# A change to a kernel

A Trainium2 kernel in Tile for eight cores. Each change is traced through the code before it is run; then its result is given, and at the end why.

## The inputs

From the reference program:

~~~python
kernel_name = 'mk_sandwich_d1_jaxref_r4_2a57c9'
_drawn_inputs = setup_float32
def setup_float32(seed: int=0):
    np.random.seed(seed)
    _w = jnp.asarray
    def _L0_attn_setup():
        import math
        import jax, jax.numpy as jnp
        import numpy as np
        NUM_HEAD = 16
        BLOCK_SIZE = 512
        def get_slopes(n):
            def pow2(n):
                start = 2 ** (-2 ** (-(math.log2(n) - 3)))
                return [start * start ** i for i in range(n)]
            if math.log2(n).is_integer():
                return pow2(n)
            c = 2 ** math.floor(math.log2(n))
            return pow2(c) + get_slopes(2 * c)[0::2][:n - c]
        key = jax.random.key(0)
        ks = jax.random.split(key, 5)
        B, T, C = (4, 512, 256)
        x = jax.random.normal(ks[0], (B, T, C), dtype=jnp.float32)
        Wq = 0.02 * jax.random.normal(ks[1], (C, C), dtype=jnp.float32)
        Wk = 0.02 * jax.random.normal(ks[2], (C, C), dtype=jnp.float32)
        Wv = 0.02 * jax.random.normal(ks[3], (C, C), dtype=jnp.float32)
        Wo = 0.02 * jax.random.normal(ks[4], (C, C), dtype=jnp.float32)
        return {'x': x, 'Wq': Wq, 'Wk': Wk, 'Wv': Wv, 'Wo': Wo}
    _L0_attn_in = _L0_attn_setup()
    def _L0_ffn_setup():
        import jax, jax.numpy as jnp
        import numpy as np
        B, S, H, I, E, TOP_K = (1, 512, 256, 512, 8, 2)
        key = jax.random.key(0)
        ks = jax.random.split(key, 6)
        x = jax.random.normal(ks[0], (B, S, H), dtype=jnp.float32)
        Wr = jax.random.normal(ks[1], (H, E), dtype=jnp.float32) * (1.0 / np.sqrt(H))
        br = jnp.zeros((E,), dtype=jnp.float32)
        W1 = jax.random.normal(ks[2], (E, H, I), dtype=jnp.float32) * (1.0 / np.sqrt(H))
        W3 = jax.random.normal(ks[3], (E, H, I), dtype=jnp.float32) * (1.0 / np.sqrt(H))
        W2 = jax.random.normal(ks[4], (E, I, H), dtype=jnp.float32) * (1.0 / np.sqrt(I))
        return {'x': x, 'Wr': Wr, 'br': br, 'W1': W1, 'W3': W3, 'W2': W2}
    _L0_ffn_in = _L0_ffn_setup()
    _d = {'L0_attn_x': _L0_attn_in['x'], 'L0_attn_Wq': _L0_attn_in['Wq'], 'L0_attn_Wk': _L0_attn_in['Wk'], 'L0_attn_Wv': _L0_attn_in['Wv'], 'L0_attn_Wo': _L0_attn_in['Wo'], 'L0_ffn_Wr': _L0_ffn_in['Wr'], 'L0_ffn_br': _L0_ffn_in['br'], 'L0_ffn_W1': _L0_ffn_in['W1'], 'L0_ffn_W3': _L0_ffn_in['W3'], 'L0_ffn_W2': _L0_ffn_in['W2']}
    _x0 = _d['L0_attn_x']
    _d['L0_attn_x'] = jax.random.normal(jax.random.fold_in(jax.random.key(0), 1), (1, 4096, 256), dtype=_x0.dtype)
    del _x0
    return _d
def setup_float32(seed=0):
    import zlib
    import numpy as np
    out = dict(_drawn_inputs(seed))
    spreads = {'L0_ffn_br': (0.0, 0.1)}
    factors = {}
    for name, (base, spread) in spreads.items():
        noise = np.random.default_rng([zlib.crc32(name.encode()), seed]).standard_normal(out[name].shape)
        drawn = base * np.exp(spread * noise) if base else spread * noise
        out[name] = jnp.asarray(drawn.astype(out[name].dtype))
    for name, factor in factors.items():
        out[name] = (out[name] * factor).astype(out[name].dtype)
    return out
def setup_inputs():
    return {k: jnp.asarray(v).astype(jnp.bfloat16) for k, v in setup_float32(0).items()}
~~~

## The kernel

This version passes the check below.

~~~python
import math
import ml_dtypes
import numpy as np
import concourse.bass as bass
from concourse import mybir
F32 = mybir.dt.float32
F16 = mybir.dt.float16
BF16 = mybir.dt.bfloat16
U32 = mybir.dt.uint32
ALU = mybir.AluOpType
ACTF = mybir.ActivationFunctionType
AX = mybir.AxisListType
NH, HD, T, C, E, I = 16, 16, 4096, 256, 8, 512
NQ = T // 8
SLOPES = [2.0 ** (-0.5 * (h + 1)) for h in range(NH)]
VS = 1.0 / 16.0
BMAX = 2.0
WIN = 2 * BMAX + 12.0
VG = 4 * 4 * (HD + 1)
VF = VG + 8
CF = C + 8
ORDER = (1, 0, 3, 2)
WAFTER = 6
BUDGET = 1
KR = 28
def input_shard_spec():
    return {}
def _pieces(v):
    out = []
    v = np.asarray(v, np.float64)
    for _ in range(3):
        p = v.astype(np.float32).astype(ml_dtypes.bfloat16)
        out.append(p)
        v = v - p.astype(np.float64)
    return out
def _tables():
    j = np.arange(T)
    jl = j % 64
    jh = j - jl
    kb = np.ones((12, T), ml_dtypes.bfloat16)
    for i in range(3):
        kb[3 + 2 * i] = jh
        kb[4 + 2 * i] = jl
    qb = np.zeros((4, 9, 4, NQ), ml_dtypes.bfloat16)
    t = np.arange(NQ)
    for g in range(4):
        for hq in range(4):
            s = SLOPES[4 * g + hq]
            for i, p in enumerate(_pieces(-s * 8 * t)):
                qb[hq, i, g] = p
            for i, p in enumerate(_pieces(s)):
                qb[hq, 3 + 2 * i, g] = p
                qb[hq, 4 + 2 * i, g] = p
    mask = np.zeros((8, 128, 128), ml_dtypes.bfloat16)
    sel = np.zeros((128, 16), ml_dtypes.bfloat16)
    p = np.arange(128)
    for hq in range(4):
        for u in range(16):
            sel[32 * hq + u, u] = 1
            for c in range(8):
                mask[c, 32 * hq + u] = np.where(p > 8 * u + c, -1e30, 0.0)
    cen = np.eye(C) - 1.0 / C
    blk = np.zeros((128, 32), ml_dtypes.bfloat16)
    for hq in range(4):
        blk[32 * hq : 32 * hq + 32, 8 * hq : 8 * hq + 8] = 1
    far = (np.arange(1024)[None, :] - 8 * p[:, None]).astype(np.float16)
    return kb, qb, mask, sel, cen.astype(ml_dtypes.bfloat16), blk, far
def _pieces_of(a, h, windowed):
    n = NQ
    if windowed:
        n = 16 + math.ceil(WIN / SLOPES[h] / 8)
    bins, cur, used = [], [], 0
    for kc in range(8 * a + 8):
        q0 = max(0, 16 * kc - 128 * a)
        q1 = min(128, 16 * kc + n - 128 * a)
        while q1 > q0:
            room = 512 - used
            if room == 0 or (kc >= 8 * a and q0 == 16 * kc - 128 * a and room < 16):
                bins.append((h, cur, used))
                cur, used = [], 0
                continue
            w = min(room, q1 - q0)
            cur.append((kc, q0, q0 + w, used))
            used += w
            q0 += w
    bins.append((h, cur, used))
    return bins
def _slots(a, windowed):
    slots, rest = [], {r: [] for r in range(4)}
    def pair(todo):
        used = []
        while True:
            left = sorted((r for r in todo if todo[r]), key=lambda r: (-len(todo[r]), r))
            if len(left) < 2:
                break
            fresh = [r for r in left if r not in used]
            two = fresh[:2] if len(fresh) >= 2 else left[:2]
            slots.append([todo[r].pop(0) for r in two])
            used = two if len(fresh) >= 2 and not used else []
    for g in (3, 2, 1, 0):
        todo = {r: [] for r in range(4)}
        for r in range(4):
            for h, cur, used in _pieces_of(a, 4 * g + r, windowed):
                (todo if used >= 480 else rest)[r].append(([(h, cur)], used))
        pair(todo)
        for r in range(4):
            rest[r] += todo[r]
    for r in range(4):
        banks = []
        for heads, used in sorted(rest[r], key=lambda b: -b[1]):
            k = next((k for k in range(len(banks)) if banks[k][1] + used <= 512), None)
            if k is None:
                banks.append((heads, used))
            else:
                more, off = banks[k]
                more = more + [(h, [(kc, q0, q1, o + off) for kc, q0, q1, o in cur]) for h, cur in heads]
                banks[k] = (more, off + used)
        rest[r] = banks
    pair(rest)
    slots += [[one] for r in range(4) for one in rest[r]]
    return slots
def _runs(starts):
    out, i = [], 0
    while i < len(starts):
        if i + 1 == len(starts):
            out.append((starts[i], 16, 1))
            break
        step, k = starts[i + 1] - starts[i], 2
        while i + k < len(starts) and starts[i + k] - starts[i + k - 1] == step:
            k += 1
        out.append((starts[i], step, k))
        i += k
    return out
def kernel(tc, ins, outs):
    nc = tc.nc
    x, wq, wk, wv, wo = (ins["L0_attn_" + n] for n in ("x", "Wq", "Wk", "Wv", "Wo"))
    wr, br, w1, w3, w2 = (ins["L0_ffn_" + n] for n in ("Wr", "br", "W1", "W3", "W2"))
    out = outs[0]
    groups = [list(range(8))]
    kb_np, qb_np, mask_np, sel_np, cen_np, blk_np, far_np = _tables()
    kb_d = nc.inline_tensor(kb_np, name="kbias")
    qb_d = nc.inline_tensor(qb_np, name="qbias")
    mask_d = nc.inline_tensor(mask_np, name="cmask")
    sel_d = nc.inline_tensor(sel_np, name="csel")
    cen_d = nc.inline_tensor(cen_np, name="ccen")
    blk_d = nc.inline_tensor(blk_np, name="cblk")
    far_d = nc.inline_tensor(far_np, name="cfar")
    idb_d = nc.inline_tensor(np.eye(128).astype(ml_dtypes.bfloat16), name="idb")
    id16_d = nc.inline_tensor(np.eye(128, dtype=np.float16), name="id16")
    id32_d = nc.inline_tensor(np.eye(128, dtype=np.float32), name="id32")
    iota_d = nc.inline_tensor(np.tile(np.arange(8, dtype=np.float32), (128, 1)), name="iota8")
    core_d = nc.inline_tensor(np.broadcast_to(np.arange(8, dtype=np.float32)[:, None, None], (8, 128, 1)).copy(), name="corec")
    pid = nc.sync.partition_id()
    from contextlib import ExitStack
    with ExitStack() as st:
        st.enter_context(tc.manual_schedule(engines={mybir.EngineType.PE, mybir.EngineType.Activation, mybir.EngineType.DVE}))
        cst = st.enter_context(tc.sbuf_pool(name="cst", bufs=1))
        wkp = st.enter_context(tc.sbuf_pool(name="wkp", bufs=3))
        pp = st.enter_context(tc.sbuf_pool(name="pp", bufs=6))
        early = ExitStack()
        stp = early.enter_context(tc.sbuf_pool(name="stp", bufs=1))
        sps = st.enter_context(tc.psum_pool(name="sps", bufs=2))
        ops = st.enter_context(tc.psum_pool(name="ops", bufs=1))
        gps = st.enter_context(tc.psum_pool(name="gps", bufs=2))
        def misc(shape, dt):
            return gps.tile(shape, dt, name="gu", tag="gu")
        xf = x[:, :, :].rearrange("o t d -> (o t) d")
        xk = stp.tile([128, 4, C], BF16, name="xk")
        xq = cst.tile([128, 4, C], BF16, name="xq")
        nc.sync.dma_start(
            out=xk[:], in_=xf.rearrange("(r i p) d -> r p i d", r=8, i=4)[bass.ds(pid, 1)].rearrange("o p i d -> (o p) i d")
        )
        wk_s = stp.tile([128, 2, C], BF16, name="wk_s")
        wv_s = stp.tile([128, 2, C], BF16, name="wv_s")
        wq_s = stp.tile([128, 2, C], BF16, name="wq_s")
        wo_s = cst.tile([128, 2, C], BF16, name="wo_s")
        cen = stp.tile([128, 2, C], BF16, name="cen")
        idb = cst.tile([128, 128], BF16, name="idbs")
        id16 = cst.tile([128, 128], F16, name="id16s")
        id32 = cst.tile([128, 128], F32, name="id32s")
        nc.scalar.dma_start(out=wk_s[:], in_=wk[:, :].rearrange("(k p) m -> p k m", p=128))
        nc.scalar.dma_start(out=cen[:], in_=cen_d[:, :].rearrange("(k p) m -> p k m", p=128))
        nc.scalar.dma_start(out=idb[:], in_=idb_d[:, :])
        nc.gpsimd.dma_start(out=wq_s[:], in_=wq[:, :].rearrange("(k p) m -> p k m", p=128))
        nc.gpsimd.dma_start(out=wv_s[:], in_=wv[:, :].rearrange("(k p) m -> p k m", p=128))
        nc.sync.dma_start(
            out=xq[:], in_=xf.rearrange("(a p r) d -> r p a d", a=4, p=128)[bass.ds(pid, 1)].rearrange("o p a d -> (o p) a d")
        )
        blk = stp.tile([128, 32], BF16, name="blk")
        warm = cst.tile([1, 8], F32, name="warm")
        nc.vector.memset(warm[:], 0.0)
        nc.scalar.activation(warm[:], warm[:], ACTF.Exp)
        kall = cst.tile([128, 4, T], BF16, name="kall")
        vall = cst.tile([128, 4, 8, VF], F16, name="vall")
        qb = stp.tile([128, 4, NQ], BF16, name="qb")
        mhalf = cst.tile([128, 8], F32, name="mhalf")
        nc.gpsimd.memset(mhalf[:], -0.5)
        nc.gpsimd.memset(qb[:], 0.0)
        for hq in range(4):
            nc.sync.dma_start(out=kall[32 * hq + 16 : 32 * hq + 28, 3, :], in_=kb_d[:, :])
        def key_bias(hq):
            nc.sync.dma_start(
                out=kall[32 * hq + 16 : 32 * hq + 28, 0:3, :], in_=kb_d[:, :].unsqueeze(1).to_broadcast([12, 3, T])
            )
        key_bias(0)
        key_bias(1)
        for hq in range(4):
            nc.sync.dma_start(out=qb[32 * hq + 16 : 32 * hq + 25, :, :], in_=qb_d[hq])
        key_bias(2)
        key_bias(3)
        sel = cst.tile([128, 16], BF16, name="sel")
        nc.sync.dma_start(out=sel[:], in_=sel_d[:, :])
        mask = cst.tile([128, 128], BF16, name="mask")
        nc.sync.dma_start(out=mask[:], in_=mask_d[bass.ds(pid, 1), :, :].rearrange("o p u -> (o p) u"))
        core = cst.tile([128, 1], F32, name="core")
        nc.sync.dma_start(out=core[:], in_=core_d[bass.ds(pid, 1), :, :].rearrange("o p u -> (o p) u"))
        nc.sync.dma_start(out=blk[:], in_=blk_d[:, :])
        nc.sync.dma_start(out=wo_s[:], in_=wo[:, :].rearrange("(k p) m -> p k m", p=128))
        nc.sync.dma_start(out=id32[:], in_=id32_d[:, :])
        nc.sync.dma_start(out=id16[:], in_=id16_d[:, :])
        iota8 = cst.tile([128, 8], F32, name="iota8s")
        nc.sync.dma_start(out=iota8[:], in_=iota_d[:, :])
        wr_s = cst.tile([128, 2, E], BF16, name="wr_s")
        nc.sync.dma_start(out=wr_s[:], in_=wr[:, :].rearrange("(k p) m -> p k m", p=128))
        br_s = cst.tile([128, E], BF16, name="br_s")
        nc.sync.dma_start(out=br_s[:], in_=br.rearrange("(o e) -> o e", o=1).to_broadcast([128, E]))
        w1_s = cst.tile([128, E, 2, I], BF16, name="w1_s")
        w3_s = cst.tile([128, E, 2, I], BF16, name="w3_s")
        w2_s = cst.tile([128, E, 4, C], BF16, name="w2_s")
        one16 = cst.tile([1, 512], F16, name="one16")
        ones1 = cst.tile([128, 1], F16, name="ones1")
        wkp_s = stp.tile([128, 2, NH, 32], F16, name="wkp_s")
        wqp_s = stp.tile([128, 2, NH, 32], F16, name="wqp_s")
        wvp_s = stp.tile([128, 2, C], F16, name="wvp_s")
        nc.vector.memset(wkp_s[:], 0.0)
        nc.vector.memset(wqp_s[:], 0.0)
        nc.vector.memset(one16[:], 0.0)
        nc.vector.memset(ones1[:], 1.0)
        vloc = stp.tile([128, 4, VF], F16, name="vloc")
        nc.gpsimd.memset(vloc[:], 1.0)
        vl4 = vloc[:, :, 0:VG].rearrange("p g (i h d) -> p g i h d", i=4, h=4)
        va = vall[:, :, :, 0:VG].rearrange("p g r (i h d) -> p g r i h d", i=4, h=4)
        def centred(w, dst, padded):
            ps = sps.tile([128, 2, 512], F32, name="sp", tag="sp")
            for mb in range(2):
                for k in range(2):
                    nc.tensor.matmul(ps[:, mb, 0:C], lhsT=cen[:, k, 128 * mb : 128 * mb + 128], rhs=w[:, k, :], start=k == 0, stop=k == 1)
            if padded:
                nc.scalar.mul(dst[:, :, :, 0:HD], ps[:, :, 0:C].rearrange("p k (h d) -> p k h d", h=NH), 16.0)
            else:
                nc.scalar.mul(dst[:], ps[:, :, 0:C], 16.0)
        def rstd(mv, eps, name, n=1):
            ve = wkp.tile([128, n], F32, name="ve", tag="ve")
            nc.vector.tensor_scalar_add(ve[:], mv[:, :, 1], eps)
            r = wkp.tile([128, n], F32, name="rs", tag="rs")
            nc.gpsimd.tensor_tensor(r[:], ve[:], mhalf[:, 0:n], ALU.pow)
            return r
        def turn(xt, name):
            xT = stp.tile([128, 2, NQ], BF16, name="xT" + name)
            for k in range(2):
                tp = misc([128, NQ], BF16)
                for i in range(4):
                    nc.tensor.transpose(tp[:, 128 * i : 128 * i + 128], xt[:, i, 128 * k : 128 * k + 128], idb[:])
                nc.scalar.copy(xT[:, k, :], tp[:])
            return xT
        def stats(xt, mv):
            s6 = wkp.tile([128, 4, 6], F32, name="s64", tag="s64")
            for i in range(4):
                nc.vector.bn_stats(s6[:, i, :], xt[:, i, :])
            for i in range(4):
                nc.vector.bn_aggr(mv[:, i, :], s6[:, i, :])
        def halves(r, name):
            hl = wkp.tile([128, 2, 4], BF16, name="hl" + name)
            nc.vector.tensor_copy(hl[:, 0, :], r[:])
            nc.vector.tensor_tensor(hl[:, 1, :], r[:], hl[:, 0, :], ALU.subtract)
            return hl
        def along(hl, rb):
            for i in range(4):
                for u in range(2):
                    nc.tensor.matmul(
                        rb[:, 128 * i : 128 * i + 128], lhsT=hl[:, u, i : i + 1].to_broadcast([128, 128]), rhs=idb[:],
                        start=u == 0, stop=u == 1,
                    )
        def proj_mm(w, xT, g, ps):
            for k in range(2):
                nc.tensor.matmul(ps, lhsT=w[:, k, 4 * g : 4 * g + 4, :], rhs=xT[:, k, :], start=k == 0, stop=k == 1)
        def scale(dst, ps, sc, rb):
            nc.vector.scalar_tensor_tensor(dst, ps, sc, rb[:], ALU.mult, ALU.mult)
        def norm2(sq, g, ps):
            nc.tensor.matmul(ps[32 * g : 32 * g + 32, :], lhsT=blk[:], rhs=sq[:], start=True, stop=True, tile_position=(0, 32 * g))
        kloc = stp.tile([128, 4, NQ], BF16, name="kloc")
        qraw = stp.tile([128, 4, NQ], BF16, name="qraw")
        qh = cst.tile([128, 4, NQ], BF16, name="qh")
        mvk = wkp.tile([128, 4, 2], F32, name="mvk")
        mvq = wkp.tile([128, 4, 2], F32, name="mvq")
        heat = misc([128, 512], F32)
        for _ in range(4):
            nc.tensor.matmul(
                heat[:], lhsT=wkp_s[:, 0, 0:4, :], rhs=wkp_s[:, 0].rearrange("p h r -> p (h r)"), start=True, stop=True
            )
        centred(wk_s, wkp_s, True)
        xkT = turn(xk, "k")
        stats(xk, mvk)
        rk = rstd(mvk, 1e-5, "k", 4)
        k3 = ops.tile([128, NQ], F32, name="k3ps", tag="o")
        proj_mm(wkp_s, xkT, 3, k3[:])
        centred(wq_s, wqp_s, True)
        k3s = stp.tile([128, NQ], F32, name="raw", tag="raw")
        nc.scalar.copy(k3s[:], k3[:])
        xqT = turn(xq, "q")
        stats(xq, mvq)
        ka = sps.tile([128, 2, 512], F32, name="sp", tag="sp")
        proj_mm(wkp_s, xkT, 2, ka[:, 0, :])
        hlk = halves(rk, "k")
        rv = wkp.tile([128, 4], F32, name="rv")
        nc.vector.tensor_scalar_mul(rv[:], rk[:], VS / 16)
        rbk = ops.tile([128, NQ], F32, name="rbk", tag="y")
        along(hlk, rbk)
        rq = rstd(mvq, 1e-5, "q", 4)
        scale(kloc[:, 3, :], k3s[:], 1 / 16, rbk)
        centred(wv_s, wvp_s, False)
        q3 = ops.tile([128, NQ], F32, name="q3ps", tag="o")
        proj_mm(wqp_s, xqT, 3, q3[:])
        hlq = halves(rq, "q")
        q3s = stp.tile([128, NQ], F32, name="raw", tag="raw")
        nc.scalar.copy(q3s[:], q3[:])
        rbq = misc([128, NQ], F32)
        along(hlq, rbq)
        rbks = stp.tile([128, NQ], F32, name="rbks")
        nc.scalar.copy(rbks[:], rbk[:])
        proj_mm(wkp_s, xkT, 1, ka[:, 1, :])
        scale(qraw[:, 3, :], q3s[:], 1 / 64, rbq)
        nc.vector.tensor_tensor(qh[:, 3, :], qraw[:, 3, :], qb[:, 3, :], ALU.add)
        scale(kloc[:, 2, :], ka[:, 0, :], 1 / 16, rbks)
        vps = []
        for i2 in range(2):
            if i2 == 0:
                ps = misc([128, 2, C], F32)[:]
            else:
                ps = sps.tile([128, 2, 512], F32, name="sp", tag="sp")[:, 0, :].rearrange("p (b c) -> p b c", b=2)
            for b in range(2):
                for k in range(2):
                    nc.tensor.matmul(
                        ps[:, b, :], lhsT=xkT[:, k, 128 * (2 * i2 + b) : 128 * (2 * i2 + b) + 128], rhs=wvp_s[:, k, :],
                        start=k == 0, stop=k == 1,
                    )
            vps.append(ps)
        rbqs = stp.tile([128, NQ], F32, name="rbqs")
        for i in range(4):
            src = vps[i // 2][:, i % 2, :].rearrange("p (g h d) -> p g h d", g=4, h=4)
            nc.scalar.mul(vl4[:, :, i, :, 0:HD], src, rv[:, i : i + 1])
        nc.scalar.copy(rbqs[:], rbq[:])
        k0 = ops.tile([128, NQ], F32, name="k0ps", tag="o")
        proj_mm(wkp_s, xkT, 0, k0[:])
        q2 = ops.tile([128, NQ], F32, name="q2ps", tag="y")
        proj_mm(wqp_s, xqT, 2, q2[:])
        q1 = misc([128, NQ], F32)
        proj_mm(wqp_s, xqT, 1, q1[:])
        q0 = misc([128, NQ], F32)
        proj_mm(wqp_s, xqT, 0, q0[:])
        scale(kloc[:, 1, :], ka[:, 1, :], 1 / 16, rbks)
        scale(kloc[:, 0, :], k0[:], 1 / 16, rbks)
        for g, ps in ((2, q2), (1, q1), (0, q0)):
            scale(qraw[:, g, :], ps[:], 1 / 64, rbqs)
            nc.vector.tensor_tensor(qh[:, g, :], qraw[:, g, :], qb[:, g, :], ALU.add)
        def largest(src, eng, ps):
            sqs = []
            for g in (3, 2, 1, 0):
                sq = stp.tile([128, NQ], BF16, name="sq", tag="sq", bufs=4)
                eng.tensor_tensor(sq[:], src[:, g, :], src[:, g, :], ALU.mult)
                sqs.append((g, sq))
            for g, sq in sqs:
                yield None
                norm2(sq, g, ps)
            mx = wkp.tile([128, 1], F32, name="n2mx")
            nc.vector.reduce_max(mx[:], ps[:], axis=AX.X)
            yield mx
        def key_norms():
            for kmx in largest(kloc, nc.vector, ops.tile([128, NQ], F32, name="nk", tag="y")):
                yield
            nc.vector.tensor_scalar_min(vloc[:, 0, VG : VG + 1], kmx[:], 60000.0)
        steps = [(a, slot) for a in ORDER for slot in _slots(a, True)]
        sc, ex = {}, {}
        def open_o():
            o_ps = ops.tile([128, 4, 128], F32, name="o_ps", tag="o")
            hold["o"] += 1
            nc.tensor.matmul(o_ps[:].rearrange("p g q -> p (g q)"), lhsT=one16[0:1, 0:128], rhs=one16[:], start=True, stop=False, skip_group_check=True)
            return o_ps
        def scores(a, slots):
            outs, work, late = [], [], []
            for i, slot in enumerate(slots):
                s_ps = sps.tile([128, 2, 512], F32, name="sp", tag="sp")
                mine = []
                for b, (heads, used) in enumerate(slot):
                    for h, cur in heads:
                        for kc, q0, q1, off in cur:
                            mine.append((sum(w[1] == b for w in mine), b, 32 * (h % 4), h // 4, kc, q0, q1, off))
                        runs = _runs([off for kc, q0, _, off in cur if q0 == 16 * kc - 128 * a])
                        late += [(sum(w[2] == b and w[1] == i for w in late), i, b, 32 * (h % 4), run) for run in runs]
                outs.append((s_ps, mine))
                work += [(w[0], i, w[1], w[2:], s_ps) for w in mine]
            for n, i, b, (r, g, kc, q0, q1, off), s_ps in sorted(work, key=lambda w: w[:3]):
                nc.tensor.matmul(
                    s_ps[:, b, off : off + q1 - q0],
                    lhsT=kall[r : r + KR, g, 128 * kc : 128 * kc + 128],
                    rhs=qh[r : r + KR, g, 128 * a + q0 : 128 * a + q1],
                    start=n == 0, stop=False, skip_group_check=True,
                )
            for n, i, b, r, (s0, step, cnt) in sorted(late, key=lambda w: w[:3]):
                v = outs[i][0][:, b, s0 : s0 + 16]
                m = sel[r : r + 32, :]
                if cnt > 1:
                    v = bass.AP(v.tensor, v.offset, [list(v.ap[0]), [step, cnt], [1, 16]])
                    m = m.unsqueeze(1).to_broadcast([32, cnt, 16])
                nc.tensor.matmul(v, lhsT=mask[r : r + 32, :], rhs=m, start=False, stop=False, skip_group_check=True)
            return outs
        def expo(slot, s_ps):
            p_sb = pp.tile([128, 2, 512], F16, name="p_sb", tag="p")
            useds = [used for _, used in slot]
            lo = min(useds)
            first = nc.scalar.activation(p_sb[:, 0 : len(slot), 0:lo], s_ps[:, 0 : len(slot), 0:lo], ACTF.Exp)
            for b, u in enumerate(useds):
                if u > lo:
                    nc.scalar.activation(p_sb[:, b, lo:u], s_ps[:, b, lo:u], ACTF.Exp)
            return p_sb, first
        def weigh(o_ps, todo):
            jobs = sorted(((w[0], i, w[1], w, p_sb) for i, (work, p_sb) in enumerate(todo) for w in work), key=lambda j: j[:3])
            jobs = [j[3:] for j in jobs]
            for (n, b, r, g, kc, q0, q1, off), p_sb in jobs:
                nc.tensor.matmul(
                    o_ps[r : r + HD + 1, g, q0:q1],
                    lhsT=va[:, g, kc // 4, kc % 4, r // 32, :],
                    rhs=p_sb[:, b, off : off + q1 - q0],
                    start=False, stop=False, skip_group_check=True, tile_position=(0, r),
                )
        flag = cst.tile([128, 1], F32, name="flag")
        def check_bound():
            for qmx in largest(qraw, nc.gpsimd, misc([128, NQ], F32)):
                yield
            kmx = wkp.tile([128, 1], F32, name="kmxa")
            nc.vector.reduce_max(kmx[:], vall[:, 0, :, VG : VG + 1].rearrange("p r o -> p (r o)"), axis=AX.X)
            nc.vector.tensor_tensor(qmx[:], qmx[:], kmx[:], ALU.mult)
            over = wkp.tile([128, 1], F16, name="over")
            nc.vector.tensor_scalar(over[:], qmx[:], BMAX * BMAX * 0.97, None, ALU.is_gt)
            for _ in range(3):
                yield
            fl = misc([128, 1], F32)
            nc.tensor.matmul(fl[:], lhsT=over[:].to_broadcast([128, 128]), rhs=ones1[:], start=True, stop=True)
            nc.vector.tensor_copy(flag[:], fl[:])
            early.close()
            late = st.enter_context(tc.sbuf_pool(name="late", bufs=1))
            hold["first"] = late.tile([128, 8, CF], BF16, name="first")
            hold["gath"] = late.tile([128, 3, 8, C], BF16, name="gath")
        def load_experts(after):
            for e in range(E):
                for d, w, k in ((w1_s, w1, "(k p) i -> p k i"), (w3_s, w3, "(k p) i -> p k i"), (w2_s, w2, "(k p) i -> p k i")):
                    one = nc.sync.dma_start(out=d[:, e], in_=w[e, :, :].rearrange(k, p=128))
                    tc.add_manual_dep(
                        one.ins, after.ins.name,
                        mybir.DependencyInfo(mybir.DependencyClass.Sync, mybir.DependencyReason.DATA),
                        reason="the expert weights follow the keys and values",
                    )
        x1s, x2ts, cws = {}, {}, {}
        hold = {"o": 0, "tail": False}
        def row_max(a):
            far = wkp.tile([128, 1024], F16, name="far", bufs=1)
            nc.sync.dma_start(out=far[:], in_=far_d[:, :])
            farm = wkp.tile([128, 1024], BF16, name="farm", bufs=1)
            nc.vector.tensor_scalar(farm[:], far[:], core[:], -1e30, ALU.is_gt, ALU.mult)
            m = wkp.tile([128, NH], F32, name="rmx")
            for h in range(NH):
                r, g = 32 * (h % 4), h // 4
                mj = wkp.tile([128, 8], F32, name="mj")
                for j in range(a + 1):
                    ps = sps.tile([128, 2, 512], F32, name="sp", tag="sp")
                    for b in range(2):
                        k0 = 1024 * j + 512 * b
                        nc.tensor.matmul(
                            ps[:, b, :], lhsT=qh[r : r + KR, g, 128 * a : 128 * a + 128], rhs=kall[r : r + KR, g, k0 : k0 + 512],
                            start=True, stop=True,
                        )
                    for b in range(2):
                        pf = ps[:, b, :]
                        if j == a:
                            sm = wkp.tile([128, 512], F32, name="smk", bufs=1)
                            nc.vector.tensor_tensor(sm[:], pf, farm[:, 512 * b : 512 * b + 512], ALU.add)
                            pf = sm[:]
                        nc.vector.reduce_max(mj[:, 2 * j + b : 2 * j + b + 1], pf, axis=AX.X)
                nc.vector.reduce_max(m[:, h : h + 1], mj[:, 0 : 2 * a + 2], axis=AX.X)
            mp = wkp.tile([128, NH, 32], BF16, name="mp")
            nc.vector.memset(mp[:], 0.0)
            nc.vector.tensor_scalar_mul(m[:], m[:], -1.0)
            for i in range(3):
                nc.vector.tensor_copy(mp[:, :, 25 + i], m[:])
                if i < 2:
                    nc.vector.tensor_tensor(m[:], m[:], mp[:, :, 25 + i], ALU.subtract)
            tp = misc([128, 4, 128], BF16)
            for g in range(4):
                nc.tensor.transpose(tp[:, g, :], mp[:, 4 * g : 4 * g + 4, :].rearrange("p h r -> p (h r)"), idb[:])
            nc.vector.tensor_tensor(qh[:, :, 128 * a : 128 * a + 128], qh[:, :, 128 * a : 128 * a + 128], tp[:], ALU.add)
        def post(a, o_ps):
            o_sb = wkp.tile([128, 4, 128], F32, name="o_sb", bufs=2)
            nc.vector.tensor_copy(o_sb[:], o_ps[:])
            yield
            yield
            hold["o"] -= 1
            t_ps = misc([128, 4, 128], F32)
            for g in range(4):
                nc.tensor.transpose(t_ps[:, g, :], o_sb[:, g, :], id32[:])
            tv = t_ps[:].rearrange("p g (h r) -> p (g h) r", h=4)
            rl = wkp.tile([128, NH, 1], F32, name="rl")
            nc.vector.reciprocal(rl[:], tv[:, :, HD : HD + 1])
            on = wkp.tile([128, NH, HD], F16, name="on")
            nc.vector.tensor_tensor(on[:], tv[:, :, 0:HD], rl[:].to_broadcast([128, NH, HD]), ALU.mult)
            for _ in range(2):
                yield
            t2 = misc([128, 2, 128], F16)
            onf = on[:].rearrange("p h d -> p (h d)")
            for k in range(2):
                nc.tensor.transpose(t2[:, k, :], onf[:, 128 * k : 128 * k + 128], id16[:])
            onT = wkp.tile([128, 2, 128], F16, name="onT")
            nc.vector.tensor_copy(onT[:], t2[:])
            yield
            a_ps = misc([128, C], F32)
            for k in range(2):
                nc.tensor.matmul(a_ps[:], lhsT=onT[:, k, :], rhs=wo_s[:, k, :], start=k == 0, stop=k == 1)
            at = wkp.tile([128, C], F32, name="at", bufs=1)
            nc.scalar.copy(at[:], a_ps[:])
            s6 = wkp.tile([128, 6], F32, name="s6", tag="s6")
            nc.vector.bn_stats(s6[:], at[:])
            mv = wkp.tile([128, 1, 2], F32, name="mvp")
            nc.vector.bn_aggr(mv[:, 0, :], s6[:])
            r = rstd(mv, 1e-5 * VS * VS, "a")
            yield
            yield
            x1 = wkp.tile([128, C], F32, name="x1", bufs=4)
            nc.vector.tensor_scalar(x1[:], at[:], mv[:, 0, 0:1], r[:], ALU.subtract, ALU.mult)
            nc.vector.tensor_tensor(x1[:], x1[:], xq[:, a, :], ALU.add)
            x1s[a] = x1
            yield
            s6 = wkp.tile([128, 6], F32, name="s6", tag="s6")
            nc.vector.bn_stats(s6[:], x1[:])
            mv = wkp.tile([128, 1, 2], F32, name="mvp")
            nc.vector.bn_aggr(mv[:, 0, :], s6[:])
            r = rstd(mv, 1e-5, "b")
            yield
            yield
            xh = wkp.tile([128, C], F16, name="xh2", bufs=2)
            if a == ORDER[-1]:
                nb = wkp.tile([128, 1], F32, name="nb")
                nc.vector.tensor_scalar(nb[:], r[:], mv[:, 0, 0:1], -1.0, ALU.mult, ALU.mult)
                nc.scalar.activation(xh[:], x1[:], ACTF.Identity, bias=nb[:], scale=r[:])
            else:
                nc.vector.tensor_scalar(xh[:], x1[:], mv[:, 0, 0:1], r[:], ALU.subtract, ALU.mult)
            yield
            t3 = misc([128, 2, 128], F16)
            for k in range(2):
                nc.tensor.transpose(t3[:, k, :], xh[:, 128 * k : 128 * k + 128], id16[:])
            x2t = wkp.tile([128, 2, 128], F16, name="x2t")
            nc.vector.tensor_copy(x2t[:], t3[:])
            x2ts[a] = x2t
            ready.extend((a, e, half) for e in range(E) for half in range(2))
            yield
            l_ps = misc([128, E], F32)
            for k in range(2):
                nc.tensor.matmul(l_ps[:], lhsT=x2t[:, k, :], rhs=wr_s[:, k, :], start=k == 0, stop=k == 1)
            lg = wkp.tile([128, E], F32, name="lg")
            nc.vector.tensor_tensor(lg[:], l_ps[:], br_s[:], ALU.add)
            mx = wkp.tile([128, 8], F32, name="mx")
            ix = wkp.tile([128, 8], U32, name="ix")
            nc.vector.max(mx[:], lg[:])
            nc.vector.max_index(ix[:], mx[:], lg[:])
            ixf = wkp.tile([128, 2], F32, name="ixf")
            nc.vector.tensor_copy(ixf[:], ix[:, 0:2])
            th = wkp.tile([128, 1], F32, name="th")
            df = wkp.tile([128, 1], F32, name="df")
            nc.vector.tensor_tensor(df[:], mx[:, 0:1], mx[:, 1:2], ALU.subtract)
            yield
            nc.scalar.activation(th[:], df[:], ACTF.Tanh, scale=0.5)
            yield
            wgt = wkp.tile([128, 2], F32, name="wgt")
            nc.vector.tensor_scalar(wgt[:, 0:1], th[:], 0.5, 0.5, ALU.mult, ALU.add)
            nc.vector.tensor_scalar(wgt[:, 1:2], th[:], -0.5, 0.5, ALU.mult, ALU.add)
            c1 = wkp.tile([128, E], F32, name="c1")
            nc.vector.tensor_scalar(c1[:], iota8[:], ixf[:, 0:1], wgt[:, 0:1], ALU.is_equal, ALU.mult)
            c2 = wkp.tile([128, E], F32, name="c2")
            nc.vector.tensor_scalar(c2[:], iota8[:], ixf[:, 1:2], wgt[:, 1:2], ALU.is_equal, ALU.mult)
            cw = wkp.tile([128, E], F32, name="cw")
            nc.vector.tensor_tensor(cw[:], c1[:], c2[:], ALU.add)
            cws[a] = cw
        pipe = {"h": None, "y": []}
        ys, accs = {}, {}
        def gate_up(a, e, half, wide):
            gu = (sps.tile([128, 2, 2, 128], F32, name="sp", tag="sp") if wide else misc([128, 2, 2, 128], F32))
            src = x2ts[a]
            for v, w in ((0, w1_s), (1, w3_s)):
                for j in range(2):
                    ic = 2 * half + j
                    for k in range(2):
                        nc.tensor.matmul(gu[:, v, j, :], lhsT=w[:, e, k, 128 * ic : 128 * ic + 128], rhs=src[:, k, :], start=k == 0, stop=k == 1)
            return gu
        def gating(gu, late):
            th = wkp.tile([128, 2, 128], F32, name="tht")
            hh = wkp.tile([128, 2, 128], BF16, name="hht", bufs=4)
            if late:
                nc.scalar.activation(th[:], gu[:, 0], ACTF.Silu)
                nc.vector.scalar_tensor_tensor(hh[:], th[:], 2.0, gu[:, 1], ALU.mult, ALU.mult)
                return hh
            nc.scalar.activation(th[:], gu[:, 0], ACTF.Tanh, scale=0.5)
            gg = wkp.tile([128, 2, 128], F32, name="ggt")
            nc.vector.scalar_tensor_tensor(gg[:], th[:], 1.0, gu[:, 0], ALU.add, ALU.mult)
            nc.vector.tensor_tensor(hh[:], gg[:], gu[:, 1], ALU.mult)
            return hh
        def second(a, e, half, hh, late):
            if half == 0:
                ys[a] = ops.tile([128, C], F32, name="y_ps", tag="o" if late and not hold["o"] and e % 2 else "y")
            for j in range(2):
                ic = 2 * half + j
                nc.tensor.matmul(ys[a][:], lhsT=hh[:, j, :], rhs=w2_s[:, e, ic, :], start=ic == 0, stop=ic == 3)
            if half == 0:
                return
            while a not in cws:
                beside(1)
            c = cws[a][:, e : e + 1]
            if e == 0:
                accs[a] = wkp.tile([128, C], F32, name="acc", bufs=2)
                nc.scalar.mul(accs[a][:], ys[a][:], c)
            elif late and not posts:
                nc.vector.scalar_tensor_tensor(accs[a][:], ys[a][:], c, accs[a][:], ALU.mult, ALU.add)
            else:
                yc = wkp.tile([128, C], F32, name="yc", bufs=2)
                nc.scalar.mul(yc[:], ys[a][:], c)
                nc.gpsimd.tensor_tensor(accs[a][:], accs[a][:], yc[:], ALU.add)
            if e == E - 1:
                dones.append(done(a, accs[a]))
        def unit(u, wide=False, late=False):
            gate(late)
            if len(pipe["y"]) > (2 if u is not None else 0):
                one, hh = pipe["y"].pop(0)
                second(*one, hh, late)
            pipe["h"] = (u, gate_up(*u, wide)) if u is not None else None
        def gate(late=False):
            h, pipe["h"] = pipe["h"], None
            if h is not None:
                pipe["y"].append((h[0], gating(h[1], late)))
        def drain(late=False):
            while pipe["h"] is not None or pipe["y"]:
                unit(None, late=late)
            while dones:
                background()
        def done(a, yt):
            s6 = wkp.tile([128, 6], F32, name="s6", tag="s6")
            nc.vector.bn_stats(s6[:], yt[:])
            mv = wkp.tile([128, 1, 2], F32, name="mvp")
            nc.vector.bn_aggr(mv[:, 0, :], s6[:])
            r = rstd(mv, 4e-5, "c")
            nc.vector.tensor_scalar_sub(yt[:], yt[:], mv[:, 0, 0:1])
            yield
            yield
            ob = wkp.tile([128, CF], BF16, name="ob")
            nc.vector.scalar_tensor_tensor(ob[:, 0:C], yt[:], r[:], x1s[a][:], ALU.mult, ALU.add)
            if a == ORDER[0]:
                nc.vector.tensor_copy(ob[:, C:CF], flag[:].to_broadcast([128, CF - C]))
            obs[a] = ob
        dones = []
        def background():
            for gen in list(dones):
                if next(gen, "end") == "end":
                    dones.remove(gen)
        obs = {}
        def send(a):
            n = CF if a == ORDER[0] else C
            to = hold["first" if a == ORDER[0] else "gath"]
            to = to[:] if a == ORDER[0] else to[:, ORDER.index(a) - 1]
            with tc.collective(replica_groups=groups, shared_outs=[to], sems=1) as cc:
                (rs,) = cc.sems
                inc = cc.remote_dma_broadcast_einops(to, obs[a][:, 0:n], remote_sem=rs, repeat="R p f -> S p R f")
                cc.wait_inc(rs, inc, acquire=[to])
            nc.sync.dma_start(out=out[:, :, :].rearrange("o (a p r) d -> a p (o r) d", a=4, p=128)[a], in_=to[:, :, 0:C])
        order = ORDER
        last = {a: max(n for n, st_ in enumerate(steps) if st_[0] == a) for a in order}
        ready, posts, sent = [], [], []
        o_of, pend = {}, []
        def beside(count):
            for _ in range(count):
                for one in list(posts):
                    for _ in range(2 if one[0] == ORDER[0] and one[0] not in x2ts else 1):
                        if next(one[1], "end") == "end":
                            posts.remove(one)
                if not (posts and hold["tail"]):
                    background()
            for d in list(obs):
                if d not in sent and not posts:
                    send(d)
                    sent.append(d)
        def fill(n):
            if ready and n >= 0:
                unit(ready.pop(0))
        def exp_of(n):
            if n < len(steps) and n not in ex:
                ex[n] = expo(steps[n][1], sc[n][0])
        def score(ns):
            ns = [n for n in ns if n < len(steps) and n not in sc]
            tiles = sorted({steps[n][0] for n in ns}, key=order.index)
            for a in tiles:
                mine = [n for n in ns if steps[n][0] == a]
                for n, o in zip(mine, scores(a, [steps[n][1] for n in mine])):
                    sc[n] = o
        def turn_of(n):
            a = steps[n][0]
            two = bool(ready) and n + 1 <= last[a]
            took = [n, n + 1] if two else [n]
            for m in took:
                exp_of(m)
            gate()
            score([took[-1] + 1, took[-1] + 2] if two else [n + 1, n + 2])
            if not two:
                exp_of(n + 1)
            if n == WAFTER:
                load_experts(ex[n][1])
            if a not in o_of:
                o_of[a] = open_o()
            pend.extend((sc[m][1], ex[m][0]) for m in took)
            if len(pend) >= 2 or took[-1] == last[a]:
                weigh(o_of[a], pend)
                pend.clear()
            if took[-1] == last[a]:
                posts.append((a, post(a, o_of[a])))
            for m in took:
                if n >= 4:
                    beside(1)
                if two:
                    exp_of(m + 2)
                    gate()
                fill(m)
            return took[-1] + 1
        kslots = kall[:].rearrange("p g (r t) -> p g r t", r=8)
        kparts = {(g, hq): kslots[32 * hq : 32 * hq + 16, g] for g in range(4) for hq in range(4)}
        with tc.collective(
            replica_groups=groups, shared_outs=[*kparts.values(), *(vall[:, g] for g in range(4))], sems=8
        ) as cc:
            tot = {}
            def send_k(g):
                tot[g] = 0
                for hq in range(4):
                    tot[g] += cc.remote_dma_broadcast_einops(
                        kparts[g, hq], kloc[32 * hq : 32 * hq + 16, g], remote_sem=cc.sems[g], repeat="R p t -> S p R t"
                    )
            def send_v(g):
                tot[4 + g] = cc.remote_dma_broadcast_einops(
                    vall[:, g], vloc[:, g], remote_sem=cc.sems[4 + g], repeat="R p f -> S p R f"
                )
            def wait_k(g):
                cc.wait_inc(cc.sems[g], tot[g], acquire=[kparts[g, hq] for hq in range(4)])
            def wait_v(g):
                cc.wait_inc(cc.sems[4 + g], tot[4 + g], acquire=[vall[:, g]])
            send_k(3)
            send_k(2)
            send_v(3)
            wait_k(3)
            for n in (0, 1):
                sc[n] = scores(steps[n][0], [steps[n][1]])[0]
            ex[0] = expo(steps[0][1], sc[0][0])
            send_k(1)
            send_v(2)
            wait_k(2)
            wait_v(3)
            send_k(0)
            send_v(1)
            norms = key_norms()
            n = 0
            while n < 5:
                n = turn_of(n)
                next(norms, None)
            for _ in norms:
                pass
            wait_v(2)
            send_v(0)
            for g in (1, 0):
                wait_k(g)
                wait_v(g)
        dones.append(check_bound())
        while n < len(steps):
            n = turn_of(n)
        hold["tail"] = True
        wide = False
        while posts or ready:
            late = True
            beside(1)
            for _ in range(1):
                if ready:
                    wide = not wide
                    unit(ready.pop(0), wide, late)
        drain(True)
        for d in obs:
            if d not in sent:
                send(d)
        anyf = wkp.tile([1, 1], F32, name="anyf")
        nc.vector.reduce_max(anyf[:], hold["first"][0:1, :, C], axis=AX.X)
        anyi = cst.tile([1, 1], mybir.dt.int32, name="anyi")
        nc.vector.tensor_copy(anyi[:], anyf[:])
        redo = nc.values_load(anyi[0:1, 0:1], min_val=0, max_val=128)
        with tc.If(redo > 0):
            cws.clear()
            for a in range(4):
                row_max(a)
                o_ps = open_o()
                for slot in _slots(a, False):
                    s_ps, work = scores(a, [slot])[0]
                    weigh(o_ps, [(work, expo(slot, s_ps)[0])])
                for _ in post(a, o_ps):
                    pass
                ready.clear()
                for e in range(E):
                    for half in range(2):
                        unit((a, e, half))
                drain()
                send(a)
~~~

## The check

Each version is built for the chip and then run in the instruction-level simulator with its race detector on. The run must end, and the outputs must be finite and agree with the reference within bounds. A version can fail by a data race, a semaphore race, a deadlock, NaN or inf, wrong values, a read of memory that it has not written, or a refusal by the build. The simulator fills memory that was never written with NaN and refuses most reads of bytes that still belong to an earlier tile. Tile gives a tile its slot at its first write; tiles of one tag take their slots in the order in which the code first writes them, while other ready work may be reordered; a deadlock over slots is found when the kernel is built. The race detector takes semaphore waits and drains, with what follows from them, as order. Queue order serves between TensorE's matmuls and transposes, except in the row-tile case below; on another engine it does not order a compute instruction's write after an earlier compute instruction's read, whatever the distance. It also counts as data races, when nothing orders them, two engines on one PSUM bank and 32-partition quadrant, reads included; two matmuls from different row tiles of one tiling mode into one bank and quadrant; and two Pool instructions in which different Q7 cores both read or both write the same 16 partitions, the cores being counted from each operand's start partition. A wait on an engine's compute instruction covers its earlier compute instructions. Most reads of SBUF or PSUM bytes last written under another tensor's name are refused, padding included.

## Change 1, to the kernel above

~~~diff
--- before.py
+++ after.py
@@ -19,8 +19,9 @@
 VG = 4 * 4 * (HD + 1)
 VF = VG + 8
 CF = C + 8
-ORDER = (1, 0, 3, 2)
+ORDER = (0, 1, 3, 2)
 WAFTER = 6
+LEAD = 3
 BUDGET = 1
 KR = 28
 def input_shard_spec():
@@ -376,13 +377,14 @@
             nc.vector.reduce_max(mx[:], ps[:], axis=AX.X)
             yield mx
         def key_norms():
-            for kmx in largest(kloc, nc.vector, ops.tile([128, NQ], F32, name="nk", tag="y")):
+            for kmx in largest(kloc, nc.vector, ops.tile([128, NQ], F32, name="nk", tag="o")):
                 yield
             nc.vector.tensor_scalar_min(vloc[:, 0, VG : VG + 1], kmx[:], 60000.0)
-        steps = [(a, slot) for a in ORDER for slot in _slots(a, True)]
+        steps = [[(a, slot) for slot in _slots(a, True)] for a in ORDER]
+        steps = steps[0][:4] + steps[1][:LEAD] + steps[0][4:] + steps[1][LEAD:] + steps[2] + steps[3]
         sc, ex = {}, {}
-        def open_o():
-            o_ps = ops.tile([128, 4, 128], F32, name="o_ps", tag="o")
+        def open_o(tag="o"):
+            o_ps = ops.tile([128, 4, 128], F32, name="o_ps", tag=tag)
             hold["o"] += 1
             nc.tensor.matmul(o_ps[:].rearrange("p g q -> p (g q)"), lhsT=one16[0:1, 0:128], rhs=one16[:], start=True, stop=False, skip_group_check=True)
             return o_ps
@@ -680,7 +682,7 @@
         order = ORDER
         last = {a: max(n for n, st_ in enumerate(steps) if st_[0] == a) for a in order}
         ready, posts, sent = [], [], []
-        o_of, pend = {}, []
+        o_of, pend = {}, {}
         def beside(count):
             for _ in range(count):
                 for one in list(posts):
@@ -719,11 +721,10 @@
             if n == WAFTER:
                 load_experts(ex[n][1])
             if a not in o_of:
-                o_of[a] = open_o()
-            pend.extend((sc[m][1], ex[m][0]) for m in took)
-            if len(pend) >= 2 or took[-1] == last[a]:
-                weigh(o_of[a], pend)
-                pend.clear()
+                o_of[a] = open_o("y" if a == ORDER[0] else "o")
+            pend.setdefault(a, []).extend((sc[m][1], ex[m][0]) for m in took)
+            if len(pend[a]) >= 2 or took[-1] == last[a]:
+                weigh(o_of[a], pend.pop(a))
             if took[-1] == last[a]:
                 posts.append((a, post(a, o_of[a])))
             for m in took:
@@ -772,10 +773,10 @@
             while n < 5:
                 n = turn_of(n)
                 next(norms, None)
-            for _ in norms:
-                pass
-            wait_v(2)
-            send_v(0)
+                next(norms, None)
+                if n == 3:
+                    wait_v(2)
+                    send_v(0)
             for g in (1, 0):
                 wait_k(g)
                 wait_v(g)
~~~

### Trace

1. The hunks in order.
   - `ORDER` becomes (0, 1, 3, 2) and `LEAD = 3` appears. This touches the `first`/`gath` choice, the flag column, `last`, `order` and post speed.
   - `nk` in `key_norms` moves from PSUM tag "y" to "o".
   - `steps` is interleaved: four slots of tile 0, three of tile 1, the rest of 0, the rest of 1, then 3 and 2.
   - `open_o` takes a tag. Tile `ORDER[0]` uses "y", the others "o".
   - `pend` becomes a dict keyed by tile.
   - Norms advance twice per trip, and `wait_v(2)` / `send_v(0)` move inside the loop at `n == 3`.

2. Slots of tile 0, by hand. `n = 16 + ceil(WIN/slope/8)` gives 528, 379, 272, 198 for h = 15..12, and 144, 107, 80, 62 for h = 11..8.
   - With a = 0 the widths are at most 128, 112, ..., 16 (sum 576). Heads 11 to 15 therefore give bins of 512 and 64. Head 10 gives 502 and 48, head 9 gives 480, head 8 gives 406.
   - Pairing g = 3 yields slots [12,13] and [14,15]. Pairing g = 2 yields [9,10], and head 11's 512 bin goes to `rest[3]`.
   - After packing, `rest` holds 2, 1, 2, 3 banks for r = 0..3. The first pair is r3 with r0: head 11 (512) beside heads 8 and 12 (406+64 = 470).
   - Three more slots follow, with low heads. Tile 0 has 7 slots, and its first four use only g = 3 and 2.

3. Slots of tile 1. Heads 13 to 15 give three 512 bins each. Head 12 gives 512, 504 and a rest bin of 448. Pairing g = 3 with counts 2, 3, 3, 3 starts [r1,r2], [r3,r0], [r1,r2]. The first three slots are pure g = 3. Steps 0..3 are thus tile 0, 4..6 tile 1, 7..9 tile 0, 10 onward tile 1, and `last[0]` is 9.

4. Are keys read before their wait? Inside the loop, `score([n + 1, n + 2])` reaches step 6 at n = 4. Steps 0..6 use g in {3, 2}, covered by `wait_k(3)` and `wait_k(2)`. Step 7, with g = 1 and 0, is scored at turn 5, after `for g in (1, 0): wait_k(g)`.

5. Are values read before their wait? Turn 1 weighs steps 0 and 1, g = 3 only, after `wait_v(3)`. Turn 2 leaves `pend[0]` with one entry. After it n is 3, so `wait_v(2)` runs, and turn 3 weighs steps 2 and 3 (g = 3, 2). Turn 4 only pends step 4. The value waits precede the value reads.

6. Does `send_v(0)` leave before the norm lands in `vloc[:, 0, VG]`? `largest` yields four Nones and then `mx`, so `key_norms` yields five times and writes the column on its sixth `next`. Two calls per trip: 2 after turn 0, 4 after turn 1, 6 after turn 2. The `n == 3` test follows both calls, so `tensor_scalar_min(vloc[:, 0, VG : VG + 1], ...)` comes first in program order and Tile tracks it. `ready` is empty this early, so n takes 1, 2, 3, 4, 5 and the test fires exactly once. `tot[4]` exists before the later `wait_v(0)`. On every core the v(2) broadcast is issued before the loop, so the moved wait closes no cycle.

7. PSUM tags "y" and "o", one bank each.
   - Tag "y" is first written by rbk, then q2, then tile 0's `o_ps` at turn 0. q2 is read by `scale` in earlier code.
   - Tag "o" takes k3, q3, k0, then `nk` (first `norm2` on the second `next`). `nk`'s reduce is the fifth `next`, before turn 4 opens tile 1's `o_ps`. No slot is requested while an unissued reader holds it.
   - Tile 0 holds "y" until `nc.vector.tensor_copy(o_sb[:], o_ps[:])` at turn 9. `ys` first needs "y" after `x2ts[0]`, later.
   - The bank total does not change: sps 4, ops 2, gps 2.

8. Accumulation bits. Two groups are open at once, tile 0 in "y" and tile 1 in "o". The Trainium skill's PSUM page says a first matmul clears bits over its own 2 KiB bank and written quadrants only. The open matmul writes 128 partitions × 512 columns, so it starts the whole bank, and different banks cannot clear each other. `norm2` into the "o" bank finishes before tile 1's opening. No accumulation is lost.

9. Can `p_sb`, bufs = 6, deadlock? Step 6 is pended alone at turn 6, while turns 7 to 9 belong to tile 0.
   - Turn 8 weighs 7 and 8. Turn 9 weighs 9, being `last[0]`. Turn 10 weighs 6 and 10.
   - The activation of 11 is issued at turn 10 before that weigh. Tiles 6..11 number exactly six, and 11 can use step 5's slot, weighed at turn 5. Step 12 comes in turn 11, after the weigh.
   - A doubled turn 10 would call `exp_of(12)` only afterwards in the beside loop, or early if 12 were in `took`; `took` would be [10, 11]. It is not doubled anyway: tile 0's post starts at turn 9 with two advances per beside, and `x2ts[0]` is set on the twelfth, at turn 14. The six slots suffice.

10. `sps`, bufs = 2: turn n runs `exp_of(n)` before scoring n+2, so the slot is read first. Could sorting tiles by `order` reverse two new steps at the 6/7 boundary? Turn 5's list [6, 7] already has 6 scored. At 3/4 order agrees with step order. Later tiles run in `ORDER`. Only one new step is ever mixed, so allocation order holds.

11. `check_bound` against the earlier post. It is queued after n = 5; its ninth advance at turn 13 writes `flag`, closes `early` and creates `first` and `gath`. `done(0)` needs sixteen units, which start no sooner than turn 14, so `flag` and `hold["first"]` exist. Its `gps` norm tile ends with `reduce_max` at turn 9; post(0)'s first `misc` comes at turn 10. Each post tile is written and read within one advance.

12. The rest. Doubled turns begin only inside tile 1's last run, so `took` never mixes tiles, and `pend.pop(a)` at `last[a]` leaves nothing behind. `load_experts` at n = 6 finds `ex[6]`, and turns are single there. `gath` indices `ORDER.index(a) - 1` are 0, 1, 2 for tiles 1, 3, 2. The output rows use `a` itself. The redo branch calls `open_o()` with "o", with all earlier "o" users read. `hold["o"]` reaches 2 and falls back by one per post.

13. Forecast. The riskiest new accesses are the earlier `send_v(0)`, closed by the sixth `next(norms, None)` before `if n == 3`, and the held `p_sb` of step 6, closed by six buffers and the weigh at turn 10. No fault survives; the version should pass.

Verdict before the run: it passes the check (chance of passing: 90 in 100).

### Result

The version passed the check.

## Why change 1 passed

A near version deadlocked:

~~~text
concourse.bass_interp.DeadlockException: Deadlock detected!
Tile o_ps_573 (needed by I-574, InstMatmult from kernel.py::389) is waiting for a slot of tag 'o' of pool 'ops' (bufs=1); all of that tag's slots are held by nk_442.
Tile sq_656 (needed by I-657, InstTensorTensor from kernel.py::371) is waiting for a slot of tag 'sq' (without tag= or offset=, a tile's tag is its name) of pool 'stp' (bufs=4); all of that tag's slots are held by sq_449, sq_650, sq_652, sq_654.
If the tiles on a line above must be live at the same time, raise bufs= for their tag or give some of them another tag.
[cut]
~~~

From that version to this one:

~~~diff
--- before.py
+++ after.py
@@ -774,9 +774,8 @@
                 n = turn_of(n)
                 next(norms, None)
+                next(norms, None)
                 if n == 3:
                     wait_v(2)
-            for _ in norms:
-                pass
-            send_v(0)
+                    send_v(0)
             for g in (1, 0):
                 wait_k(g)
~~~

The riskiest place is the slot of tag "o" in pool `ops` (bufs=1). `key_norms` now takes `nk` there, and `open_o("y" if a == ORDER[0] else "o")` wants the same slot at turn 4, where tile 1 starts.

The slot of `nk` is free only after its last reader, `reduce_max` in `largest`, is done. That line runs on the fifth `next`: the first makes the squares, and the second to fifth each add one `norm2`.

With two `next(norms, None)` per trip, the fifth and sixth follow turn 2, so the reduce is written before turn 4 opens its tile. The sixth writes `vloc[:, 0, VG : VG + 1]`, so `send_v(0)` at `n == 3` carries a finished column.

The near version had one call per trip, so the fifth came after turn 4. Its message shows `o_ps_573` waiting for `nk_442`. TensorE, which the kernel lists in `tc.manual_schedule`, keeps code order, so the fourth `norm2` stood behind the opening matmul that waited for that norm's own tile. The second line fits: `sq_449` is likely the square which that `norm2` never read, while three later squares held the other slots and `sq_656` waited. That a tile takes its slot at its first write comes from the stated check, the cycle from the code and message.

On a chip. No chip run of this version is shown, and a pass in the simulator leaves that open.

The trace in hindsight. Step 7 decided it: `nk`'s reduce "is the fifth next, before turn 4 opens tile 1's o_ps". Recounted, that holds, since two calls per trip reach five after turn 2. Step 6's sixth call after turn 2 also holds.

Step 11 is false in "Each post tile is written and read within one advance": `o_sb` is written on the first advance and read on the third, `on` on the third and read on the fifth. The sentence holds for post's `gps` tiles.

Step 10's "Only one new step is ever mixed" left out doubled turns, which can score two new steps; the sort still follows `ORDER` there. The pass settles the doubt about six `p_sb` buffers in step 9 for this build.

To carry over. When a PSUM tile moves to a one-slot tag that a later tile also uses, and a generator issues its work in portions, count the `next` calls up to its last reader and check that this falls before the later tile's first write.
